# Moving the per-state dt·x·B product of the scan from the Vector engine to GpSimd, with a new semaphore and a two-state lead

A Trainium2 kernel in raw Bass, reviewed for correctness before it was run.

## The reference

~~~python
import numpy as np
import jax
import jax.numpy as jnp
def _softmax(x, axis=-1):
    return jax.nn.softmax(x, axis=axis)
def _gelu(x):
    return jax.nn.gelu(x, approximate=True)
def _silu(x):
    return jax.nn.silu(x)
def _sigmoid(x):
    return jax.nn.sigmoid(x)
def _layernorm(x, axis=-1, eps=1e-05):
    m = jnp.mean(x, axis=axis, keepdims=True)
    v = jnp.var(x, axis=axis, keepdims=True)
    return (x - m) / jnp.sqrt(v + eps)
def _scatter_add(tgt, idx, src, axis=0):
    return tgt.at[idx].add(src)
def _segment_sum(src, seg, n):
    return jax.ops.segment_sum(src, seg, n)
kernel_name = 'mk_prb_d1_jaxref_r8_4913ad'
def setup_inputs(seed: int=0):
    np.random.seed(seed)
    _w = jnp.asarray
    def _L0_attn_setup():
        import jax, jax.numpy as jnp
        import numpy as np
        def soft_clamp(x, lo, hi, sharpness):
            c = (hi + lo) / 2.0
            r = (hi - lo) / 2.0
            xn = (x - c) / (r + 1e-08)
            return jnp.tanh(xn * sharpness) / sharpness * r + c
        key = jax.random.key(seed)
        ks = jax.random.split(key, 7)
        B, L, D, N = (2, 256, 128, 16)
        x = jax.random.normal(ks[0], (B, L, D), dtype=jnp.float32)
        Wdt = jax.random.normal(ks[1], (D, D), dtype=jnp.float32) * 0.02
        bdt = jnp.full((D,), -2.0, dtype=jnp.float32)
        WB = jax.random.normal(ks[2], (N, D), dtype=jnp.float32) * (1.0 / np.sqrt(D))
        WC = jax.random.normal(ks[3], (N, D), dtype=jnp.float32) * (1.0 / np.sqrt(D))
        A_log = jax.random.normal(ks[4], (D, N), dtype=jnp.float32) * 0.1
        Dp = jnp.full((D,), 0.1, dtype=jnp.float32)
        return {'x': x, 'Wdt': Wdt, 'bdt': bdt, 'WB': WB, 'WC': WC, 'A_log': A_log, 'Dp': Dp}
    _L0_attn_in = _L0_attn_setup()
    def _L0_ffn_setup():
        import jax, jax.numpy as jnp
        import numpy as np
        H = 128
        E = 64
        K = 8
        G = 8
        TOPK_GROUP = 4
        I_MOE = 64
        I_SHARED = 256
        SCALE = 2.5
        def relu2(x):
            return jnp.square(jax.nn.relu(x))
        def _route(xf, router_w, correction_bias):
            T = xf.shape[0]
            logits = xf @ router_w.T
            scores = jax.nn.sigmoid(logits)
            sfc = scores + correction_bias[None, :]
            grp = sfc.reshape(T, G, E // G)
            top2, _ = jax.lax.top_k(grp, 2)
            group_scores = top2.sum(-1)
            _, gidx = jax.lax.top_k(group_scores, TOPK_GROUP)
            gmask = jnp.zeros((T, G), sfc.dtype).at[jnp.arange(T)[:, None], gidx].set(1.0)
            emask = jnp.repeat(gmask, E // G, axis=1)
            masked = jnp.where(emask > 0, sfc, 0.0)
            _, tidx = jax.lax.top_k(masked, K)
            tw = jnp.take_along_axis(scores, tidx, axis=1)
            tw = tw / (tw.sum(-1, keepdims=True) + 1e-20)
            return (tidx, tw * SCALE)
        key = jax.random.key(seed)
        ks = jax.random.split(key, 7)
        x = jax.random.normal(ks[0], (2, 128, H), dtype=jnp.float32)
        router_w = jax.random.normal(ks[1], (E, H), dtype=jnp.float32) * 0.02
        correction_bias = jax.random.normal(ks[2], (E,), dtype=jnp.float32) * 0.01
        up_w = jax.random.normal(ks[3], (E, H, I_MOE), dtype=jnp.float32) * 0.02
        down_w = jax.random.normal(ks[4], (E, I_MOE, H), dtype=jnp.float32) * 0.02
        shared_up_w = jax.random.normal(ks[5], (H, I_SHARED), dtype=jnp.float32) * 0.02
        shared_down_w = jax.random.normal(ks[6], (I_SHARED, H), dtype=jnp.float32) * 0.02
        return {'x': x, 'router_w': router_w, 'correction_bias': correction_bias, 'up_w': up_w, 'down_w': down_w, 'shared_up_w': shared_up_w, 'shared_down_w': shared_down_w}
    _L0_ffn_in = _L0_ffn_setup()
    _d = {'L0_attn_x': _L0_attn_in['x'], 'L0_attn_Wdt': _L0_attn_in['Wdt'], 'L0_attn_bdt': _L0_attn_in['bdt'], 'L0_attn_WB': _L0_attn_in['WB'], 'L0_attn_WC': _L0_attn_in['WC'], 'L0_attn_A_log': _L0_attn_in['A_log'], 'L0_attn_Dp': _L0_attn_in['Dp'], 'L0_ffn_router_w': _L0_ffn_in['router_w'], 'L0_ffn_correction_bias': _L0_ffn_in['correction_bias'], 'L0_ffn_up_w': _L0_ffn_in['up_w'], 'L0_ffn_down_w': _L0_ffn_in['down_w'], 'L0_ffn_shared_up_w': _L0_ffn_in['shared_up_w'], 'L0_ffn_shared_down_w': _L0_ffn_in['shared_down_w']}
    _x0 = _d['L0_attn_x']
    _d['L0_attn_x'] = jax.random.normal(jax.random.fold_in(jax.random.key(seed), 1), (2, 2048, 128), dtype=_x0.dtype)
    del _x0
    return _d
def reference(L0_attn_x, L0_attn_Wdt, L0_attn_bdt, L0_attn_WB, L0_attn_WC, L0_attn_A_log, L0_attn_Dp, L0_ffn_router_w, L0_ffn_correction_bias, L0_ffn_up_w, L0_ffn_down_w, L0_ffn_shared_up_w, L0_ffn_shared_down_w):
    def _L0_attn_ref(x, Wdt, bdt, WB, WC, A_log, Dp):
        import jax, jax.numpy as jnp
        import numpy as np
        def soft_clamp(x, lo, hi, sharpness):
            c = (hi + lo) / 2.0
            r = (hi - lo) / 2.0
            xn = (x - c) / (r + 1e-08)
            return jnp.tanh(xn * sharpness) / sharpness * r + c
        dt = soft_clamp(jax.nn.softplus(x @ Wdt.T + bdt), 0.001, 0.1, 0.5)
        B_param = x @ WB.T
        C_param = x @ WC.T
        A = -jnp.exp(soft_clamp(A_log, -5.0, 5.0, 0.5))
        dt_A = soft_clamp(dt[..., None] * A[None, None], -8.0, 8.0, 0.5)
        dA = jnp.exp(dt_A)
        dB = dt[..., None] * B_param[:, :, None, :]
        dA_t = jnp.moveaxis(dA, 1, 0)
        dB_t = jnp.moveaxis(dB, 1, 0)
        x_t = jnp.moveaxis(x, 1, 0)
        C_t = jnp.moveaxis(C_param, 1, 0)
        h0 = jnp.zeros(x.shape[:1] + (x.shape[2], A.shape[1]), dtype=jnp.float32)
        def step(h, inp):
            dAt, dBt, xt, Ct = inp
            h = dAt * h + dBt * xt[..., None]
            h_norm = jnp.sqrt(jnp.sum(h * h, axis=(1, 2), keepdims=True))
            scale = jnp.minimum(20.0 / (h_norm + 1e-08), 1.0)
            h = h * scale
            y = jnp.einsum('bdn,bn->bd', h, Ct) + Dp * xt
            return (h, y)
        _, ys = jax.lax.scan(step, h0, (dA_t, dB_t, x_t, C_t))
        return jnp.moveaxis(ys, 0, 1)
    def _L0_ffn_ref(x, router_w, correction_bias, up_w, down_w, shared_up_w, shared_down_w):
        import jax, jax.numpy as jnp
        import numpy as np
        H = 128
        E = 64
        K = 8
        G = 8
        TOPK_GROUP = 4
        I_MOE = 64
        I_SHARED = 256
        SCALE = 2.5
        def relu2(x):
            return jnp.square(jax.nn.relu(x))
        def _route(xf, router_w, correction_bias):
            T = xf.shape[0]
            logits = xf @ router_w.T
            scores = jax.nn.sigmoid(logits)
            sfc = scores + correction_bias[None, :]
            grp = sfc.reshape(T, G, E // G)
            top2, _ = jax.lax.top_k(grp, 2)
            group_scores = top2.sum(-1)
            _, gidx = jax.lax.top_k(group_scores, TOPK_GROUP)
            gmask = jnp.zeros((T, G), sfc.dtype).at[jnp.arange(T)[:, None], gidx].set(1.0)
            emask = jnp.repeat(gmask, E // G, axis=1)
            masked = jnp.where(emask > 0, sfc, 0.0)
            _, tidx = jax.lax.top_k(masked, K)
            tw = jnp.take_along_axis(scores, tidx, axis=1)
            tw = tw / (tw.sum(-1, keepdims=True) + 1e-20)
            return (tidx, tw * SCALE)
        B, S, Hd = x.shape
        xf = x.reshape(-1, Hd)
        T = xf.shape[0]
        tidx, tw = _route(xf.astype(jnp.float32), router_w, correction_bias)
        combine = jnp.zeros((T, E), xf.dtype).at[jnp.arange(T)[:, None], tidx].add(tw.astype(xf.dtype))
        def body(acc, ew):
            wu, wd, c = ew
            return (acc + c[:, None] * (relu2(xf @ wu) @ wd), None)
        routed, _ = jax.lax.scan(body, jnp.zeros_like(xf), (up_w, down_w, combine.T))
        shared = relu2(xf @ shared_up_w) @ shared_down_w
        return (routed + shared).reshape(B, S, Hd)
    x = L0_attn_x
    xn = _layernorm(x, axis=-1)
    x = x + _L0_attn_ref(xn, L0_attn_Wdt, L0_attn_bdt, L0_attn_WB, L0_attn_WC, L0_attn_A_log, L0_attn_Dp) + _L0_ffn_ref(xn, L0_ffn_router_w, L0_ffn_correction_bias, L0_ffn_up_w, L0_ffn_down_w, L0_ffn_shared_up_w, L0_ffn_shared_down_w)
    return x
_drawn_inputs = setup_inputs
def setup_inputs(seed=0):
    import zlib
    import numpy as np
    out = dict(_drawn_inputs(seed))
    spreads = {'L0_attn_bdt': (-2.0, 0.2), 'L0_attn_Dp': (0.10000000149011612, 0.6)}
    factors = {'L0_ffn_router_w': 8.0,
     'L0_ffn_correction_bias': 8.0,
     'L0_ffn_up_w': 8.0,
     'L0_ffn_down_w': 8.0,
     'L0_ffn_shared_up_w': 4.821,
     'L0_ffn_shared_down_w': 4.444,
     'L0_attn_A_log': 4.056}
    for name, (base, spread) in spreads.items():
        noise = np.random.default_rng([zlib.crc32(name.encode()), seed]).standard_normal(out[name].shape)
        drawn = base * np.exp(spread * noise) if base else spread * noise
        out[name] = jnp.asarray(drawn.astype(out[name].dtype))
    for name, factor in factors.items():
        out[name] = (out[name] * factor).astype(out[name].dtype)
    return out
~~~

## The kernel before

This version passed the check below.

Parts that the change does not touch are left out, as marked.

~~~python
from contextlib import ExitStack
import numpy as np
import concourse.bass as bass
from concourse import mybir
F32 = mybir.dt.float32
F32R = mybir.dt.float32r
BF16 = mybir.dt.bfloat16
I32 = mybir.dt.int32
ALU = mybir.AluOpType
ACT = mybir.ActivationFunctionType
AX = mybir.AxisListType
P = 128
NORM_LIMIT = 20.0
SAFE_SQUARE = NORM_LIMIT * NORM_LIMIT * 0.99
DT_MID, DT_HALF = (0.1 + 0.001) / 2, (0.1 - 0.001) / 2
def layer_program(nc, x_in, wdt_in, bdt_in, wb_in, wc_in, alog_in, dp_in, rw_in, cbias_in,
                  up_in, down_in, sup_in, sdown_in, out):
    BATCH, SEQ, D = x_in.shape
    N = wb_in.shape[0]
    E, _, I = up_in.shape
    SH = sup_in.shape[1]
    T = BATCH * SEQ
    CT = 512
    NCH = T // CT
    CPB = SEQ // CT
    KB = CT // P
    PAIRS = E // 2
    SHP = SH // P
    SLOTS = PAIRS + SHP
    QUARTERS = 4
    G, TOPG = 8, 4
    BUFS = 4
    SBUFS = 4
    COPIES = 4
    GCOPIES = 1 if COPIES == 1 else 2
    PAD = 1024
    LAG = 3
    EG = E // G
# ... lines 39 to 44 left out
    kept = nc.dram_tensor("rest_kept_dram", (P, T), F32).ap()
    bc_dram = nc.dram_tensor("bc_dram", (NCH, COPIES, N * 2 * CT + PAD), F32).ap()
    gate_dram = nc.dram_tensor("gate_dram", (NCH, GCOPIES, E * CT + PAD), F32).ap()
# ... lines 48 to 53 left out
    with ExitStack() as ctx:
        def sb(name, shape, dt=F32):
            return ctx.enter_context(nc.sbuf_tensor(name, shape, dt))
        def sem(name):
            return ctx.enter_context(nc.semaphore(name))
# ... lines 59 to 69 left out
        halves = sb("halves", [P, KB])
        dt_all, dtx_all = sb("dt_all", [P, T]), sb("dtx_all", [P, T])
        bc_all = sb("bc_all", [2 * N, T])
        x_hi, x_lo = sb("x_hi", [P, 2 * CT], F32R), sb("x_lo", [P, 2 * CT], F32R)
# ... lines 74 to 93 left out
        gate_rows = sb("gate_rows", [P, SBUFS, 2, CT])
        bc_rows = sb("bc_rows", [P, BUFS, 2, CT])
        b_rows, c_rows = bc_rows[:, :, 0, :], bc_rows[:, :, 1, :]
        hsq = sb("hsq", [P, 2, CT], BF16)
        carry = sb("carry", [P, N])
# ... lines 99 to 107 left out
        PARTS = [(0, 1, P), (1, 1, 2 * N), (2, P // E, E)]
# ... lines 109 to 113 left out
        QW = E * I // QUARTERS
        up_raw = [dtx_all[:, QW * (q + 1):QW * (q + 2)] for q in range(QUARTERS - 1)] + [dt_all[:, 2 * QW:3 * QW]]
        small = dt_all[:, 0:2 * P].rearrange("p (a k) -> p a k", a=2)
        sup_raw = dt_all[:, 3 * P:3 * P + SH]
        alog = dt_all[:, 1024:1024 + N]
        th = dt_all[:, 1088:1088 + N]
        ea = dt_all[:, 1152:1152 + N]
        def bank(name, banks=1):
            return ctx.enter_context(nc.psum_tensor(name, [P, banks * CT], F32))
        U = [bank("U0"), bank("U1")]
        DC = [bank("DC0"), bank("DC1")]
        DN = bank("DN", 2)
        GR = bank("GR")
        M = bank("M")
        w_small, w_late, w_sdown = sem("w_small"), sem("w_late"), sem("w_sdown")
        w_up = [sem(f"w_up{q}") for q in range(QUARTERS)]
        w_down = [sem(f"w_down{q}") for q in range(QUARTERS)]
        const_ready, pool_init = sem("const_ready"), sem("pool_init")
        wt_ready, proj_ready, up_high, up_split, act_init, dve_init = (
            sem("wt_ready"), sem("proj_ready"), sem("up_high"), sem("up_split"), sem("act_init"), sem("dve_init"))
        x_loaded, xr_loaded, stored = sem("x_loaded"), sem("xr_loaded"), sem("stored")
        dve_prep, pool_prep, act_prep = sem("dve_prep"), sem("pool_prep"), sem("act_prep")
        var_ready, rstd_ready, xn_ready = sem("var_ready"), sem("rstd_ready"), sem("xn_ready")
        xt_done, xhi_ready, xlo_ready = sem("xt_done"), sem("xhi_ready"), sem("xlo_ready")
        z_done, z_copied, sp_ready, th_ready, dt_ready, dtx_ready = (
            sem("z_done"), sem("z_copied"), sem("sp_ready"), sem("th_ready"),
            sem("dt_ready"), sem("dtx_ready"))
        bc_done, bc_ready, bc_stored = sem("bc_done"), sem("bc_ready"), sem("bc_stored")
        lg_done, lg_copied, lgt_done, sig_exp = sem("lg_done"), sem("lg_copied"), sem("lgt_done"), sem("sig_exp")
        log_done = sem("log_done")
        sig_one, sig_ready, sfc_ready = sem("sig_one"), sem("sig_ready"), sem("sfc_ready")
        cc_ready, ct_done, gate_ready, gate_stored = sem("cc_ready"), sem("ct_done"), sem("gate_ready"), sem("gate_stored")
        sig_log, root_ready, rootq_ready, roots_done, wsum_ready, wroot_ready = (
            sem("sig_log"), sem("root_ready"), sem("rootq_ready"), sem("roots_done"), sem("wsum_ready"), sem("wroot_ready"))
        up_done, gated_done, relu_done, sq_done, down_done = (
            sem("up_done"), sem("gated_done"), sem("relu_done"), sem("sq_done"), sem("down_done"))
        tanh_done, exp_done, db_done, scan_done = (
            sem("tanh_done"), sem("exp_done"), sem("db_done"), sem("scan_done"))
        ym_done, yacc_done, carry_done, hsq_done, norm_done = (
            sem("ym_done"), sem("yacc_done"), sem("carry_done"), sem("hsq_done"), sem("norm_done"))
        zpos_ready, rest_begun = sem("zpos_ready"), sem("rest_begun")
        dn_copied, rest_done, rest_kept, s_rest = sem("dn_copied"), sem("rest_done"), sem("rest_kept"), sem("s_rest")
        g_loaded = [sem(f"g_loaded{j}") for j in range(SBUFS)]
        b_loaded = [sem(f"b_loaded{j}") for j in range(BUFS)]
        ot_ready, ot_done, res_ready, gmax_done = (
            sem("ot_ready"), sem("ot_done"), sem("res_ready"), sem("gmax_done"))
        g_end, flag_ready = sem("g_end"), sem("flag_ready")
        ot_begun = sem("ot_begun")
        passed = sem("passed")
        s_step_dve = sem("s_step_dve")
        s_col, s_bc, s_exp, s_ss, s_norm, s_sqrt, s_ot, s_otd, s_res, s_store, s_xr = (
            sem("s_col"), sem("s_bc"), sem("s_exp"), sem("s_ss"), sem("s_norm"),
            sem("s_sqrt"), sem("s_ot"), sem("s_otd"), sem("s_res"), sem("s_store"), sem("s_xr"))
        def wait(eng, s, value):
            if not isinstance(value, int) or value > 0:
                eng.wait_ge(s, value)
        def alone(eng):
            eng.sem_inc(passed, 1)
        def act_at(slot):
            return act[:, slot % 3, :] if slot < PAIRS else (wexp[:, :] if slot == PAIRS else zt[:, :])
        def sl(c):
            return bass.ds(c * CT, CT)
        def par(c):
            return bass.ds((c % 2) * CT, CT)
        DVE_PREP = 21
        POOL_PREP = 2
        class Chain:
            def __init__(self, eng, s, base):
                self.eng, self.s, self.base, self.n = eng, s, base, 0
            def then(self, ins):
                ins.then_inc(self.s, 1)
                self.n += 1
            def wait(self, by_itself=False):
                wait(self.eng, self.s, self.base + self.n)
                if by_itself:
                    alone(self.eng)
        def carries(c, n):
            full = c - c // CPB
            return N * full + (n + 1 if (c + 1) % CPB else 0)
        def wait_read(eng, c, slot):
            if slot < 0:
                c, slot = c - 1, slot + SLOTS
            if slot < PAIRS:
                wait(eng, gated_done, c * PAIRS + slot + 1)
            else:
                wait(eng, relu_done, c * SHP + slot - PAIRS + 1)
        block = ctx.enter_context(nc.Block())
        @block.sync
        def _(sp):
            sp.dma_start(xs[:, :, :], x_chunk(0)).then_inc(x_loaded, 16)
            sp.dma_start(small[:, 0, :], wdt_in).then_inc(w_small, 16)
            sp.dma_start(small[0:N, 1, :], wb_in).then_inc(w_small, 16)
            sp.dma_start(small[N:2 * N, 1, :], wc_in).then_inc(w_small, 16)
            sp.dma_start(small[2 * N:2 * N + E, 1, :], rw_in).then_inc(w_small, 16)
            for q in range(QUARTERS):
                e0, e1 = q * E // QUARTERS, (q + 1) * E // QUARTERS
                sp.dma_start(up_raw[q].rearrange("p (e i) -> p e i", i=I),
                             up_in[e0:e1].rearrange("e h i -> h e i")).then_inc(w_up[q], 16)
# ... lines 212 to 214 left out
            def x_in_time(c, first, last):
                if not first:
                    wait(sp, stored, 16 * (c - 1))
                    alone(sp)
                    sp.dma_start(xr[:, :, :], x_chunk(c - 1)).then_inc(xr_loaded, 16)
                if not last:
                    sp.wait_ge(xn_ready, c + 1)
                    alone(sp)
                    sp.dma_start(xs[:, :, :], x_chunk(c + 1)).then_inc(x_loaded, 16)
            def store_rest(c):
                sp.wait_ge(rest_done, c + 1)
                alone(sp)
                sp.dma_start(kept[:, sl(c)], rest[:, par(c)]).then_inc(rest_kept, 16)
            def store_result(c):
                sp.wait_ge(res_ready, c + 1)
                alone(sp)
                sp.dma_start(out_chunk(c), res[:, :, :]).then_inc(stored, 16)
            def rows(c, n, first):
                j = n % BUFS
                if n == 0:
                    sp.wait_ge(bc_stored, 32 * (c + 1))
                    alone(sp)
                if not first or n >= BUFS:
                    sp.wait_ge(scan_done, c * N + n - BUFS + 1)
                if n == BUFS:
                    sp.wait_ge(ym_done, c * N + 1)
                elif not first or n > BUFS:
                    sp.wait_ge(yacc_done, c * (N - 1) + n - BUFS + (1 if n < BUFS else 0))
                alone(sp)
                for r in range(COPIES):
                    part = slice(r * P // COPIES, (r + 1) * P // COPIES)
                    sp.dma_start(bc_rows[part, j, :, :], bc_rows_of(c)[r:r + 1, n].broadcast_to([P // COPIES, 2, CT])
                                 ).then_inc(b_loaded[j], 16)
            def gates_in(c, i):
                k = c * (PAIRS // 2) + i
# ... lines 250 to 261 left out
            def transfers(c, first, last):
                for n in range(N):
                    if n == 0:
                        x_in_time(c, first, last)
                    if n == BUFS + 4 and not first:
                        store_rest(c - 1)
                        store_result(c - 1)
# ... lines 269 to 285 left out
            with sp.If(safe == 0):
                with sp.Fori(0, NCH) as c:
                    sp.dma_start(rest[:, 0:CT], kept[:, sl(c)]).then_inc(s_rest, 16)
                    sp.dma_start(xr[:, :, :], x_chunk(c)).then_inc(s_xr, 16)
                    sp.wait_ge(s_res, c + 1)
# ... lines 291 to 295 left out
        def _(pool):
            g = nc.gpsimd
            n_init = [0]
            def init(ins):
                ins.then_inc(pool_init, 1)
                n_init[0] += 1
                pool.wait_ge(pool_init, n_init[0])
            init(g.memset(ident[:, :], 0.0))
            init(g.affine_select(out=ident[:, :], in_=ident[:, :], compare_op=ALU.not_equal, fill=1.0,
# ... lines 305 to 307 left out
            def prep(pc, slot):
                chain = chains["p"]
                if slot == 1:
                    pool.wait_ge(var_ready, pc + 1)
                    alone(pool)
                    chain.then(g.tensor_scalar(vare[:, :], mv[:, :, 1], 1e-5, None, ALU.add))
                    chain.wait(True)
                    g.tensor_tensor(rstd[:, :], vare[:, :], halves[:, :], ALU.pow).then_inc(rstd_ready, 1)
                if slot == 7:
                    pool.wait_ge(xlo_ready, pc + 1)
                    pool.wait_ge(xhi_ready, pc + 1)
                    alone(pool)
                    chain.then(g.tensor_tensor(xt[:, :], x_hi[:, par(pc)].bitcast(F32),
                                               x_lo[:, par(pc)].bitcast(F32), ALU.add))
                if slot == 15:
                    pool.wait_ge(zpos_ready, pc + 1)
                    pool.wait_ge(log_done, pc + 1)
                    g.tensor_tensor(poly[:, :], poly[:, :], zpos[:, :], ALU.add).then_inc(sp_ready, 1)
                if slot == 25:
                    pool.wait_ge(wsum_ready, pc + 1)
                    g.tensor_tensor(wroot[:, :], wsum[:, :], halves[:, :], ALU.pow).then_inc(wroot_ready, 1)
                if slot == 14:
                    pool.wait_ge(sig_ready, pc + 1)
                    alone(pool)
                    g.tensor_tensor(sfc[:, :, :], sig[:, :, :], cbias[:, :].unsqueeze(1).broadcast_to([P, KB, E]),
                                    ALU.add).then_inc(sfc_ready, 1)
                if slot == 19:
                    pool.wait_ge(dt_ready, pc + 1)
                    alone(pool)
                    g.tensor_tensor(dtx_all[:, sl(pc)], dt_all[:, sl(pc)], xt[:, :], ALU.mult).then_inc(dtx_ready, 1)
                if slot == 30:
                    if not isinstance(pc, int) or pc > 1:
                        pool.wait_ge(rest_kept, 16 * (pc - 1))
                        alone(pool)
                    g.tensor_tensor(rest[:, par(pc)], xt[:, :], dp[:, 0:1].broadcast_to([P, CT]),
                                    ALU.mult).then_inc(rest_begun, 1)
            def split_up(q):
                cols = slice(q * E * I // QUARTERS, (q + 1) * E * I // QUARTERS)
                pool.wait_ge(up_high, q + 1)
                g.tensor_tensor(up_lo[:, cols], up_raw[q], up_hi[:, cols].bitcast(F32),
                                ALU.subtract).then_inc(up_split, 1)
            def out_begin(c):
                wait(pool, yacc_done, (c + 1) * (N - 1))
                pool.wait_ge(rest_begun, c + 1)
                alone(pool)
                g.tensor_tensor(ot[:, :], rest[:, par(c)], yacc[:, :], ALU.add).then_inc(ot_begun, 1)
            def out_end(c, last=False):
                pool.wait_ge(dn_copied, c + 1)
                pool.wait_ge(ot_begun, c + 1)
                alone(pool)
                if not last:
                    g.tensor_tensor(ot[:, :], ot[:, :], zt[:, :], ALU.add).then_inc(ot_ready, 1)
                g.tensor_tensor(rest[:, par(c)], rest[:, par(c)], zt[:, :], ALU.add).then_inc(rest_done, 1)
            def main(c, slot):
                n = slot // 2 - 1
                if slot % 2 == 0 and 1 <= n < N:
                    pool.wait_ge(ym_done, c * N + n + 1)
                    wait(pool, yacc_done, c * (N - 1) + n - 1)
                    g.tensor_tensor(yacc[:, :], yacc[:, :], c_rows[:, n % BUFS, :], ALU.add).then_inc(yacc_done, 1)
            chains = {}
            def chunk(c, first, last):
                if not last:
                    chains["p"] = Chain(pool, pool_prep, (c + 1) * POOL_PREP)
                for slot in range(SLOTS):
                    if slot == 0 and not first:
                        out_begin(c - 1)
                    if first and slot in (2, 6, 10):
                        split_up(1 + (slot - 2) // 4)
                    if slot == 3 and not first:
                        out_end(c - 1)
                    main(c, slot)
                    if not last:
                        prep(c + 1, slot)
                assert last or chains["p"].n == POOL_PREP, chains["p"].n
            chains["p"] = Chain(pool, pool_prep, 0)
            for slot in range(SLOTS):
                if slot == 17:
                    pool.wait_ge(w_late, 5 * 16)
                prep(0, slot)
            chunk(0, True, False)
            for c in range(1, NCH - 1):
                chunk(c, False, False)
            chunk(NCH - 1, False, True)
            out_begin(NCH - 1)
            out_end(NCH - 1, True)
        @block.scalar
        def _(act_e):
            a = nc.scalar
            act_e.dma_start(alog, alog_in).then_inc(w_late, 16)
            act_e.dma_start(sup_raw, sup_in).then_inc(w_late, 16)
            act_e.dma_start(bdt[:, :], col(bdt_in)).then_inc(w_late, 16)
            act_e.dma_start(dp[:, :], col(dp_in)).then_inc(w_late, 16)
            act_e.dma_start(cbias[:, :], cbias_in.rearrange("(a e) -> a e", a=1).broadcast_to([P, E])).then_inc(w_late, 16)
            def constants():
                act_e.wait_ge(w_late, 5 * 16)
                a.activation(th, alog, ACT.Tanh, scale=0.1).then_inc(act_init, 1)
                act_e.wait_ge(act_init, 1)
                a.activation(ea, th, ACT.Exp, scale=10.0).then_inc(act_init, 1)
                a.activation(sup_hi[:, :], sup_raw, ACT.Copy).then_inc(act_init, 1)
            act_e.wait_ge(wt_ready, 2)
            for part in PARTS:
                i = a.activation(proj_part(proj_hi, *part), transposed(*part), ACT.Copy)
            i.then_inc(proj_ready, 1)
            def prep(pc, slot):
                if slot == 6:
                    act_e.wait_ge(xt_done, pc + 1)
                    alone(act_e)
                    a.activation(x_hi[:, par(pc)], M[:, :], ACT.Copy).then_inc(xhi_ready, 1)
                if slot == 9:
                    act_e.wait_ge(lg_done, pc + 1)
                    a.activation(logit[:, :], M[:, :], ACT.Copy).then_inc(lg_copied, 1)
                if slot == 11:
                    act_e.wait_ge(lgt_done, pc + 1)
# ... lines 421 to 425 left out
                if slot == 13:
                    act_e.wait_ge(z_done, pc + 1)
                    wait(act_e, sp_ready, pc)
                    if not isinstance(pc, int) or pc > 1:
                        act_e.wait_ge(rest_done, pc - 1)
                    a.activation(zt[:, :], M[:, :], ACT.Identity, bias=bdt[:, 0:1]).then_inc(z_copied, 1)
# ... lines 432 to 450 left out
                if slot == 16:
                    act_e.wait_ge(bc_done, pc + 1)
                    alone(act_e)
                    a.activation(bc_all[:, sl(pc)], M[0:2 * N, :], ACT.Copy).then_inc(bc_ready, 1)
                    act_e.wait_ge(bc_ready, pc + 1)
                    alone(act_e)
                    for w in range(2):
                        act_e.dma_start(bc_rows_of(pc)[:, :, w, :].rearrange("r n t -> n r t"),
                                        bc_all[w * N:(w + 1) * N, sl(pc)].unsqueeze(1).broadcast_to([N, COPIES, CT])
                                        ).then_inc(bc_stored, 16)
                if slot == 17:
# ... lines 462 to 464 left out
                if slot == 18:
                    act_e.wait_ge(th_ready, pc + 1)
                    alone(act_e)
                    a.activation(dt_all[:, sl(pc)], zt[:, :], ACT.Identity, scale=2.0 * DT_HALF,
                                 bias=dtmid[:, 0:1]).then_inc(dt_ready, 1)
                if slot == 27:
# ... lines 471 to 477 left out
            def main(c, slot):
                n = slot // 2
                if n < N and slot % 2 == 0:
                    wait(act_e, ym_done, c * N + n - 1)
                    wait(act_e, hsq_done, c * N + n - 1)
                    if c or n > 1:
                        cc_, nn_ = (c, n - 2) if n > 1 else (c - 1, N + n - 2)
                        wait(act_e, carry_done, carries(cc_, nn_))
                    a.activation(DC[n % 2][:, :], dt_all[:, sl(c)], ACT.Tanh, scale=a16[:, n:n + 1]).then_inc(tanh_done, 1)
                if n < N and slot % 2 == 1:
                    act_e.wait_ge(tanh_done, c * N + n + 1)
                    a.activation(DC[n % 2][:, :], DC[n % 2][:, :], ACT.Exp, scale=16.0).then_inc(exp_done, 1)
                if slot:
                    square(c, slot - 1)
                if slot % 2 == 1 and 1 <= n <= N:
                    state(c, n - 1)
            def state(c, n):
# ... lines 495 to 499 left out
            def square(c, slot):
                s = c * SLOTS + slot
                if slot < PAIRS:
                    act_e.wait_ge(gated_done, c * PAIRS + slot + 1)
                else:
                    act_e.wait_ge(up_done, s + 1)
                    act_e.wait_ge(sq_done, s - 1)
# ... lines 507 to 517 left out
            def chunk(c, first, last):
                for slot in range(SLOTS):
                    if slot == 3 and not first:
                        dn_copy(c - 1)
                    if slot == 0:
                        act_e.wait_ge(dt_ready, c + 1)
                        if not first:
                            square(c - 1, SLOTS - 1)
                    main(c, slot)
                    if not last:
                        prep(c + 1, slot)
            for slot in range(SLOTS):
# ... lines 530 to 555 left out
        def _(dve):
# ... lines 557 to 560 left out
            def constants(slot):
# ... lines 562 to 567 left out
                if slot == 8:
                    dve.wait_ge(act_init, 3)
                    v.tensor_tensor(sup_lo[:, :], sup_raw, sup_hi[:, :].bitcast(F32), ALU.subtract)
                    v.tensor_scalar(a16[:, :], ea, -1.0 / 16, None, ALU.mult).then_inc(dve_init, 1)
                if slot == 12:
                    dve.wait_ge(up_high, 1)
# ... lines 574 to 578 left out
            RECIP_AT = {12: [0, 1], 13: [2, 3]}
            def prep(pc, slot):
# ... lines 581 to 593 left out
                if slot == 3:
                    dve.wait_ge(rstd_ready, pc + 1)
                    wait(dve, lgt_done, pc)
                    for k in range(KB):
                        i = v.tensor_scalar(xn[:, k, :], xs[:, k, :], mv[:, k, 0:1], rstd[:, k:k + 1],
                                            ALU.subtract, ALU.mult)
                    i.then_inc(xn_ready, 1)
                if slot == 7:
# ... lines 602 to 619 left out
                if slot == 16:
                    op(v.tensor_tensor, t2b[:, :, :], t2b[:, :, :], t2c[:, :, :], ALU.max)
                    dve.wait_ge(rootq_ready, 2 * pc + 1)
                    v.tensor_tensor(rootq[:, :, :], rootq[:, :, :], sig1[:, :, :], ALU.mult).then_inc(roots_done, 1)
                if slot == 16.5:
                    ch.wait()
# ... lines 626 to 637 left out
                if slot == 18.5:
                    op(v.memset, gtop[:, :, TOPG:], 3.0e38)
                    dve.wait_ge(rootq_ready, 2 * pc + 2)
                    v.tensor_tensor(root[:, :, :], root[:, :, :], rootq[:, :, :], ALU.mult).then_inc(roots_done, 1)
                if slot == 19:
                    ch.wait(True)
# ... lines 644 to 650 left out
                if slot == 20:
                    op(v.tensor_tensor, masked[:, :, :].rearrange("p k (g e) -> p (k g) e", g=G), sfc_g,
                       dup(g1c[:, :], EG), ALU.mult)
                if slot == 20.5:
                    op(v.tensor_scalar, masked[:, :, :], masked[:, :, :], 0.0, None, ALU.add)
                if slot in (21, 21.5):
                    ch.wait(True)
                    for k in range(KB // 2) if slot == 21 else range(KB // 2, KB):
                        i = v.max(top8[:, k, :], masked[:, k, :])
                    ch.then(i)
                if slot in (22, 22.5):
                    ch.wait(True)
                    for k in range(KB // 2) if slot == 22 else range(KB // 2, KB):
                        i = v.match_replace(out=picked[:, k, :], in_to_replace=top8[:, k, :],
                                            in_values=masked[:, k, :], imm_value=-3.0e38)
# ... lines 666 to 668 left out
                if slot == 23.5:
                    op(v.tensor_tensor, masked[:, :, :], picked[:, :, :], sig[:, :, :], ALU.mult)
                if slot == 24:
                    op(v.tensor_reduce, wsum[:, :], masked[:, :, :], axis=AX.X, op=ALU.add)
                    dve.wait_ge(roots_done, 2 * pc + 2)
                    wait(dve, ct_done, pc)
                    ch.then(v.tensor_tensor(cc[:, :, :].rearrange("p k (h s) -> p k s h", h=2),
                                            picked[:, :, :].rearrange("p k (s h) -> p k s h", h=2),
                                            root[:, :, :].rearrange("p k (s h) -> p k s h", h=2), ALU.mult))
                if slot == 24.5:
                    ch.wait()
                    v.tensor_scalar(wsum[:, :], wsum[:, :], 1e-20, 1 / 2.5, ALU.add, ALU.mult).then_inc(wsum_ready, 1)
                if slot == 26:
                    dve.wait_ge(wroot_ready, pc + 1)
                    v.tensor_tensor(cc[:, :, :], cc[:, :, :], wroot[:, :].unsqueeze(2).broadcast_to([P, KB, E]),
                                    ALU.mult).then_inc(cc_ready, 1)
            def mul(c, slot):
                k = c * PAIRS + slot
# ... lines 687 to 690 left out
                v.scalar_tensor_tensor(out=relu[:, slot % 2, :], in0=U[slot % 2][:, :], scalar=0.0,
                                       in1=gate_rows[:, k // 2 % SBUFS, slot % 2, :],
                                       op0=ALU.max, op1=ALU.mult).then_inc(gated_done, 1)
            def ymul(c, n):
                dve.wait_ge(scan_done, c * N + n + 1)
                dve.wait_ge(b_loaded[n % BUFS], 16 * COPIES * (c * (N // BUFS) + n // BUFS + 1))
                if n == 0:
                    wait(dve, ot_begun, c)
                dst = c_rows[:, n % BUFS, :] if n else yacc[:, :]
                v.tensor_tensor(dst, DC[n % 2][:, :], c_rows[:, n % BUFS, :], ALU.mult).then_inc(ym_done, 1)
            def norms(c):
                dve.wait_ge(norm_done, (c + 1) * N)
                v.tensor_reduce(gmax[:, c:c + 1], GR[0:1, :], axis=AX.X, op=ALU.max).then_inc(gmax_done, 1)
            def result(c):
                dve.wait_ge(ot_done, c + 1)
                dve.wait_ge(xr_loaded, 16 * (c + 1))
                v.tensor_tensor(res[:, :, :], M[:, :].rearrange("p (k d) -> p k d", k=KB), xr[:, :, :],
                                ALU.add).then_inc(res_ready, 1)
            chains = {}
            def chunk(c, first, last):
                if not last:
                    chains["v"] = Chain(dve, dve_prep, (c + 1) * DVE_PREP)
                for slot in range(SLOTS):
                    n = slot // 2
                    if slot == 0:
                        dve.wait_ge(dtx_ready, c + 1)
                    if 1 <= slot <= PAIRS:
                        mul(c, slot - 1)
                    if slot % 2 == 0 and 1 <= n <= N:
                        ymul(c, n - 1)
                    if slot == 3 and not first:
                        norms(c - 1)
                    if not last:
                        prep(c + 1, slot - 0.5)
                    if slot == 5 and not first:
                        result(c - 1)
                    if slot % 2 == 0 and n < N:
                        b = b_rows[:, n % BUFS, :]
                        dve.wait_ge(b_loaded[n % BUFS], 16 * COPIES * (c * (N // BUFS) + n // BUFS + 1))
                        v.tensor_tensor(b, dtx_all[:, sl(c)], b, ALU.mult).then_inc(db_done, 1)
                    if slot % 2 == 1 and n < N:
                        dve.wait_ge(db_done, c * N + n + 1)
                        dve.wait_ge(exp_done, c * N + n + 1)
                        initial = 0.0
                        if c % CPB:
                            dve.wait_ge(carry_done, carries(c - 1, n))
                            initial = carry[:, n:n + 1]
                        v.tensor_tensor_scan(DC[n % 2][:, :], DC[n % 2][:, :], b_rows[:, n % BUFS, :], initial,
                                             ALU.mult, ALU.add).then_inc(scan_done, 1)
                    if not last:
                        prep(c + 1, slot)
                assert last or chains["v"].n == DVE_PREP, chains["v"].n
            chains["v"] = Chain(dve, dve_prep, 0)
            for slot in range(SLOTS):
                prep(0, slot - 0.5)
                prep(0, slot)
                constants(slot)
            chunk(0, True, False)
            for c in range(1, NCH - 1):
                chunk(c, False, False)
            chunk(NCH - 1, False, True)
            norms(NCH - 1)
            dve.wait_ge(down_done, NCH * SLOTS)
            dve.wait_ge(ot_begun, NCH)
            v.tensor_tensor(ot[:, :], ot[:, :], DN[:, par(NCH - 1)], ALU.add).then_inc(ot_ready, 1)
            result(NCH - 1)
            dve.wait_ge(gmax_done, NCH)
            v.tensor_reduce(gmt[:, :], gmax[:, :], axis=AX.X, op=ALU.max).then_inc(g_end, 1)
            dve.wait_ge(g_end, 1)
            v.tensor_scalar(flag[:, :], gmt[:, :], SAFE_SQUARE, None, ALU.is_lt).then_inc(flag_ready, 1)
            dve.wait_ge(flag_ready, 1)
            safe = dve.value_load(flag[0:1, 0:1])
            with dve.If(safe == 0):
                v.memset(ones[:, :], 1.0)
                v.memset(hs[:, :, :], 0.0).then_inc(s_step_dve, 1)
                STEP = 11
                with dve.Fori(0, SEQ) as t:
# ... lines 768 to 777 left out
                    dve.wait_ge(s_exp, 2 * t + 2)
                    link(v.tensor_tensor(hs[:, :, :], hs[:, :, :], da[:, :, :], ALU.mult))
                    dve.wait_ge(s_bc, t + 1)
                    link(v.tensor_copy(bcs[:, :, :], M[:, 0:4 * N].rearrange("p (b n) -> p b n", b=2)))
                    linked()
                    for b in range(2):
                        link(v.scalar_tensor_tensor(out=hs[:, b, :], in0=bcs[:, b, 0:N], scalar=dtx_all[:, bass.ds(t + b * SEQ, 1)],
                                                    in1=hs[:, b, :], op0=ALU.mult, op1=ALU.add))
                    linked()
                    for b in range(2):
                        i = v.scalar_tensor_tensor(out=junk[:, b, :], in0=hs[:, b, :], scalar=1.0, in1=hs[:, b, :],
                                                   op0=ALU.mult, op1=ALU.mult, accum_out=ss[:, b:b + 1])
                    i.then_inc(s_ss, 1)
                    dve.wait_ge(s_sqrt, t + 1)
# ... lines 792 to 794 left out
                    linked()
                    link(v.tensor_scalar(scl[:, :], scl[:, :], NORM_LIMIT, 1.0, ALU.mult, ALU.min))
                    linked()
                    for b in range(2):
                        link(v.tensor_scalar(hs[:, b, :], hs[:, b, :], scl[:, b:b + 1], None, ALU.mult))
                    linked()
                    for b in range(2):
                        link(v.scalar_tensor_tensor(out=junk[:, b, :], in0=hs[:, b, :], scalar=1.0, in1=bcs[:, b, N:2 * N],
                                                    op0=ALU.mult, op1=ALU.mult, accum_out=ss[:, b:b + 1]))
                    linked()
                    for b in range(2):
                        i = v.tensor_copy(dt_all[:, bass.ds(t + b * SEQ, 1)], ss[:, b:b + 1])
                    assert cnt[0] == STEP, cnt[0]
                with dve.Fori(0, NCH) as c:
                    dve.wait_ge(s_rest, 16 * (c + 1))
                    v.tensor_tensor(ot[:, :], rest[:, 0:CT], dt_all[:, sl(c)], ALU.add).then_inc(s_ot, 1)
                    dve.wait_ge(s_otd, c + 1)
                    dve.wait_ge(s_xr, 16 * (c + 1))
# ... lines 813 to 815 left out
        def _(pe):
# ... lines 817 to 830 left out
            def prep(pc, slot):
                if slot == 6:
                    pe.wait_ge(xn_ready, pc + 1)
                    if not isinstance(pc, int) or pc > 1:
                        pe.wait_ge(res_ready, pc - 1)
                    transposes(lambda k: xn[:, k, :]).then_inc(xt_done, 1)
# ... lines 837 to 859 left out
            def down_mm(c, slot):
                s = c * SLOTS + slot
                pe.wait_ge(sq_done, s + 1)
                w = down[:, slot, :] if slot < PAIRS else sdown[:, slot - PAIRS, :]
                mm(DN[:, par(c)], w, act_at(slot), start=slot == 0, stop=slot == SLOTS - 1).then_inc(down_done, 1)
            def norm(c, n):
# ... lines 866 to 869 left out
            def chunk(c, first, last):
                for slot in range(SLOTS):
                    n = slot // 2
                    if slot == 0:
                        pe.wait_ge(xlo_ready, c + 1)
                    if first and slot % (PAIRS // QUARTERS) == 0 and slot < PAIRS:
                        pe.wait_ge(up_split, slot // (PAIRS // QUARTERS) + 1)
                    wait_read(pe, c, slot - 2)
# ... lines 878 to 935 left out
_INS = ['L0_attn_x', 'L0_attn_Wdt', 'L0_attn_bdt', 'L0_attn_WB', 'L0_attn_WC', 'L0_attn_A_log', 'L0_attn_Dp',
        'L0_ffn_router_w', 'L0_ffn_correction_bias', 'L0_ffn_up_w', 'L0_ffn_down_w', 'L0_ffn_shared_up_w',
        'L0_ffn_shared_down_w']
def kernel(**inputs):
# ... lines 940 to 943 left out
    for name in _INS:
        a = np.ascontiguousarray(inputs[name])
        arrays[f"in_{name}"] = a
        args.append(nc.dram_tensor(f"in_{name}", a.shape, mybir.dt.from_np(a.dtype), kind="ExternalInput").ap())
    out = nc.dram_tensor("out_0", arrays["in_L0_attn_x"].shape, F32, kind="ExternalOutput").ap()
# ... lines 949 to 952 left out
~~~

## The change

The Vector engine carries the expert gating, the scan and the y product, so the change takes the multiplication `dtx * B` off it. GpSimd now does that in-place product for every state `n`, two states ahead of the scan (`LEAD = 2`), and signals `dbp_done`. The scan waits on `dbp_done` in place of `db_done`. `B_POOL` keeps the split between the two engines adjustable.

~~~diff
--- before.py
+++ after.py
@@ -146,10 +146,10 @@
         sig_log, root_ready, rootq_ready, roots_done, wsum_ready, wroot_ready = (
             sem("sig_log"), sem("root_ready"), sem("rootq_ready"), sem("roots_done"), sem("wsum_ready"), sem("wroot_ready"))
         up_done, gated_done, relu_done, sq_done, down_done = (
             sem("up_done"), sem("gated_done"), sem("relu_done"), sem("sq_done"), sem("down_done"))
-        tanh_done, exp_done, db_done, scan_done = (
-            sem("tanh_done"), sem("exp_done"), sem("db_done"), sem("scan_done"))
+        tanh_done, exp_done, db_done, dbp_done, scan_done = (
+            sem("tanh_done"), sem("exp_done"), sem("db_done"), sem("dbp_done"), sem("scan_done"))
         ym_done, yacc_done, carry_done, hsq_done, norm_done = (
             sem("ym_done"), sem("yacc_done"), sem("carry_done"), sem("hsq_done"), sem("norm_done"))
         zpos_ready, rest_begun = sem("zpos_ready"), sem("rest_begun")
         dn_copied, rest_done, rest_kept, s_rest = sem("dn_copied"), sem("rest_done"), sem("rest_kept"), sem("s_rest")
@@ -174,8 +174,10 @@
         def sl(c):
             return bass.ds(c * CT, CT)
         def par(c):
             return bass.ds((c % 2) * CT, CT)
+        B_POOL = [n for n in range(N)]
+        LEAD = 2
         DVE_PREP = 21
         POOL_PREP = 2
         class Chain:
             def __init__(self, eng, s, base):
@@ -357,10 +359,21 @@
                 alone(pool)
                 if not last:
                     g.tensor_tensor(ot[:, :], ot[:, :], zt[:, :], ALU.add).then_inc(ot_ready, 1)
                 g.tensor_tensor(rest[:, par(c)], rest[:, par(c)], zt[:, :], ALU.add).then_inc(rest_done, 1)
+            def inject(c, n):
+                if n >= N:
+                    c, n = c + 1, n - N
+                if c < NCH and n in B_POOL:
+                    b = b_rows[:, n % BUFS, :]
+                    if n < LEAD:
+                        pool.wait_ge(dtx_ready, c + 1)
+                    pool.wait_ge(b_loaded[n % BUFS], 16 * (c * (N // BUFS) + n // BUFS + 1))
+                    g.tensor_tensor(b, dtx_all[:, sl(c)], b, ALU.mult).then_inc(dbp_done, 1)
             def main(c, slot):
                 n = slot // 2 - 1
+                if slot % 2 == 1 and slot < 2 * N:
+                    inject(c, slot // 2 + LEAD)
                 if slot % 2 == 0 and 1 <= n < N:
                     pool.wait_ge(ym_done, c * N + n + 1)
                     wait(pool, yacc_done, c * (N - 1) + n - 1)
                     g.tensor_tensor(yacc[:, :], yacc[:, :], c_rows[:, n % BUFS, :], ALU.add).then_inc(yacc_done, 1)
@@ -383,8 +396,10 @@
             for slot in range(SLOTS):
                 if slot == 17:
                     pool.wait_ge(w_late, 5 * 16)
                 prep(0, slot)
+            for n in range(LEAD):
+                inject(0, n)
             chunk(0, True, False)
             for c in range(1, NCH - 1):
                 chunk(c, False, False)
             chunk(NCH - 1, False, True)
@@ -723,14 +738,17 @@
                     if not last:
                         prep(c + 1, slot - 0.5)
                     if slot == 5 and not first:
                         result(c - 1)
-                    if slot % 2 == 0 and n < N:
+                    if slot % 2 == 0 and n < N and n not in B_POOL:
                         b = b_rows[:, n % BUFS, :]
                         dve.wait_ge(b_loaded[n % BUFS], 16 * COPIES * (c * (N // BUFS) + n // BUFS + 1))
                         v.tensor_tensor(b, dtx_all[:, sl(c)], b, ALU.mult).then_inc(db_done, 1)
                     if slot % 2 == 1 and n < N:
-                        dve.wait_ge(db_done, c * N + n + 1)
+                        if n in B_POOL:
+                            dve.wait_ge(dbp_done, c * len(B_POOL) + B_POOL.index(n) + 1)
+                        else:
+                            dve.wait_ge(db_done, c * (N - len(B_POOL)) + n - sum(m < n for m in B_POOL) + 1)
                         dve.wait_ge(exp_done, c * N + n + 1)
                         initial = 0.0
                         if c % CPB:
                             dve.wait_ge(carry_done, carries(c - 1, n))
~~~

## The check

The check is the build for the chip, then a run in the instruction-level simulator with its race detector on. The run must end, and the outputs must be finite and agree with the reference within bounds. The ways it can end:

A. it passes
B. a data race: two accesses to the same memory (SBUF, PSUM or DRAM) that nothing orders, a PSUM bank conflict among them
C. a semaphore race: a wait that different increments can meet, or an increment or clear that is not ordered with a wait and can change what the wait sees
D. deadlock or hang: instructions wait on each other for ever, whether the build finds the cycle, the simulator stops, or the run times out
E. NaN or inf turns up in an output or on the way
F. wrong values: finite, but they differ from the reference by more than the check allows
G. a read of memory that was never written or still holds another tile's data, or an access out of bounds
H. the build refuses the kernel: no space, an operand or instruction that the hardware rules do not allow, or a check of the builder such as low-precision accumulation
I. the chip stops the program with an error

## The review, before the run

Sizes: T = 4096, CT = 512, NCH = 8, N = 16, BUFS = 4, COPIES = 4, SLOTS = 34.

**b_loaded against bc_rows (highest risk).** The writer of `bc_rows[:, j]` is SP. `rows` issues one DMA per copy, `for r in range(COPIES)`, each covering 32 partitions and each ending in `.then_inc(b_loaded[j], 16)`. One row therefore adds 64 to its semaphore.

The removed Vector path waited for `16 * COPIES * (c * (N // BUFS) + n // BUFS + 1)`, and `ymul` still does. The new `inject` waits for `16 * (c * (N // BUFS) + n // BUFS + 1)`, without `COPIES`.

- c=0, n=0: the wait is 16 and the full row is 64. One DMA of four can release GpSimd, which then reads and writes all 128 partitions. Three of the four DMA writes are not ordered before that access. Any of the four increments might be the one that meets the wait.
- c=0, n=4 (again j=0): the wait is 32 and the semaphore already holds 64 from row 0. Nothing of the new row is awaited.
- c=7, n=12: the wait is 512 and the full count is 2048. The gap grows with every trip.

Another path might order the two. SP issues row n=4 after `scan_done >= 1` and `ym_done >= 1`. GpSimd reaches `inject(0, 4)` in slot 5, after `ym_done >= 2` in slot 4. Both follow the old use of the slot, but nothing orders the DMA's landing against GpSimd. `dtx_ready` is awaited only for n < 2 and does not concern the DMA. The Vector engine no longer waits on `b_loaded` before the scan, and `ymul` does so only after the scan.

The in-place product thus conflicts with the incoming DMA as read against write and as write against write. If GpSimd goes first, the raw B row lands over the product and the scan uses B without dt·x. The lead of two states may let the data land in time in one run, but that is no ordering. The Trainium skill's page "DMA: Bandwidth & Descriptors" also says that a count filled by several DMAs in flight does not show which bytes have landed.

**dbp_done counts.** The prologue injects n = 0, 1. Each chunk's odd slots 1..31 inject n = 2..17, with 16 and 17 carried to the next chunk and dropped when `c < NCH` fails. That makes 16 per chunk, in order. The scan waits for `c * 16 + n + 1`. Safe.

**db_done.** No one increments it now, and no one waits on it, because `B_POOL` holds every n. Safe.

**Reuse of b after the scan.** The next row's DMA waits for `scan_done` of n-4, which follows `dbp_done`, so the old product is protected. Safe.

**dtx_all.** GpSimd writes it in slot 19, and `inject` waits for `dtx_ready` at n = 0 and 1. Later states follow in program order. Safe.

**Deadlock.** Take even the strongest wait. `inject(c, 16)` in slot 29 needs row 0 of the next chunk. That row needs `scan_done` and `yacc_done` for n = 12, finished by slot 26. Injecting n=k+2 in slot 2k+1 needs yacc of k-2 from slot 2k-2. The scan of k+2 is in Vector slot 2k+5. No cycle is visible in the lines shown, and the weak wait blocks even less.

**Build and operands.** The operands are fp32 SBUF tensors starting at partition 0, with equal 512-wide shapes and no PSUM. GpSimd may run this. One extra semaphore is added. Safe.

**Numerics.** The fp32 product is the same, on another engine.

Least trust: the threshold in `inject`'s wait on `b_loaded[n % BUFS]`. The detector should name either the unordered DMA and GpSimd accesses to `bc_rows`, or the wait that several DMAs can meet. From n=4 on, old increments alone meet the wait, which is a plain data race.

A 0.02, B 0.53, C 0.31, D 0.02, E 0.02, F 0.06, G 0.03, H 0.01, I 0.00

Forecast: B

## The result

The version failed with a semaphore race.

~~~text
SemaphoreRace: Pool (I-1783) waits for semaphore $183 b_loaded0 >= 16, which can be met by SP (I-72) (incremented it to 16) and also by SP (I-75) (incremented it to 64): on hardware the wait may pass after either.
~~~

## The repair

A later version passed the same check. Against the failing version:

~~~diff
--- before.py
+++ after.py
@@ -361,19 +361,19 @@
                     g.tensor_tensor(ot[:, :], ot[:, :], zt[:, :], ALU.add).then_inc(ot_ready, 1)
                 g.tensor_tensor(rest[:, par(c)], rest[:, par(c)], zt[:, :], ALU.add).then_inc(rest_done, 1)
             def inject(c, n):
                 if n >= N:
                     c, n = c + 1, n - N
                 if c < NCH and n in B_POOL:
                     b = b_rows[:, n % BUFS, :]
                     if n < LEAD:
                         pool.wait_ge(dtx_ready, c + 1)
-                    pool.wait_ge(b_loaded[n % BUFS], 16 * (c * (N // BUFS) + n // BUFS + 1))
+                    pool.wait_ge(b_loaded[n % BUFS], 16 * COPIES * (c * (N // BUFS) + n // BUFS + 1))
                     g.tensor_tensor(b, dtx_all[:, sl(c)], b, ALU.mult).then_inc(dbp_done, 1)
             def main(c, slot):
                 n = slot // 2 - 1
                 if slot % 2 == 1 and slot < 2 * N:
                     inject(c, slot // 2 + LEAD)
                 if slot % 2 == 0 and 1 <= n < N:
                     pool.wait_ge(ym_done, c * N + n + 1)
                     wait(pool, yacc_done, c * (N - 1) + n - 1)
                     g.tensor_tensor(yacc[:, :], yacc[:, :], c_rows[:, n % BUFS, :], ALU.add).then_inc(yacc_done, 1)
~~~

## Why

**The fault.** The wait that `inject` places before its product is too small by the factor `COPIES`:

`pool.wait_ge(b_loaded[n % BUFS], 16 * (c * (N // BUFS) + n // BUFS + 1))`

SP fills one slot of `bc_rows` with `COPIES = 4` DMAs. The loop `for r in range(COPIES):` in `rows` issues one DMA per 32 partitions, and each ends in `.then_inc(b_loaded[j], 16)`. A complete row therefore adds 64. The Vector wait that `n not in B_POOL` now skips and the untouched wait in `ymul` both use `16 * COPIES * (...)`.

**How the message comes about.** For `b_loaded0`, n must be a multiple of `BUFS = 4`. The formula gives 16 only when c = 0 and n // 4 = 0, so the wait in the message is that of `inject(0, 0)`, GpSimd's first call in `for n in range(LEAD):`.

Row 0 of chunk 0 is loaded by four DMAs on `b_loaded0`. The message has SP's I-72 raising it to 16 and I-75 raising it to 64. Four consecutive numbers and counts from 16 to 64 fit the four copies of that row.

Nothing orders the completion of these four. Any one of them can supply the first 16, so a wait for 16 does not identify which quarter of the partitions has landed. The product that follows reads and writes all 128 partitions of `b`. That ambiguity is what the tool reports as a semaphore race.

**Later trips.** The same line gets worse by count. At c = 0, n = 4 it waits for 32. By then GpSimd has waited for `ym_done` of 2 in slot 4, and `ymul(0, 0)` had itself waited for 64, so row 0 alone meets the wait. The new row's DMAs are then not awaited at all. Only the report for `inject(0, 0)` is shown, so how later trips would be reported is not known.

**The repair.** Its one changed line multiplies the threshold by `COPIES`. The wait for `inject(0, 0)` becomes 64, which is the sum of all four increments, so it can pass only after the last of them, in whatever order they arrive.

No later increment can fill the count early. The next row for slot 0, n = 4, is issued after SP's `scan_done` wait of 1. That scan waits for `dbp_done`, which GpSimd increments only after this wait and its product. The same chain holds for each slot: the row for n + 4 waits for the scan of n, which waits for the product of n.

The threshold thus equals all that can have been issued on that semaphore by then, and the order from DMA to product is real. The repair cures the fault and does not merely silence the check.

**Lines with no part in it.** `B_POOL`, `LEAD`, the `dbp_done` counts, the `dtx_ready` wait, the calls to `inject` in `main` and the prologue, and the scan's new wait all stand unchanged in the version that passed.

**Not settled.** The evidence does not show whether the failing run's product actually touched a slot with a copy still missing. It does not show what its output values would have been, or whether a data race would also have been reported had the run continued.

## On a chip

Yes, it could do harm: GpSimd may multiply B rows that have not landed, or a late DMA may overwrite the product, and the scan would then use wrong values without any error. This rests on the code's counts and on the Trainium skill's "DMA: Bandwidth & Descriptors", which says that a semaphore shared by DMAs in flight can reach a value before a given DMA has landed and that stale data was seen on trn2 this way. Whether it happens in a given run depends on timing, and no chip run is shown.

## The review in hindsight

The review found the line, the missing `COPIES` and the 16 against 64, and wrote that "Any of the four increments might be the one that meets the wait". That is the reported fault, almost word for word, yet the forecast was B.

The step that went wrong is the closing one: "From n=4 on, old increments alone meet the wait, which is a plain data race." The count is right, but it concerns a later trip, and the question was how the version fails first.

GpSimd's program order settles which trip comes first. `for n in range(LEAD): inject(0, n)` runs before `chunk(0, True, False)`, so `inject(0, 0)` with its threshold of 16 is met long before `inject(0, 4)` in slot 5. At that first wait no old increments exist. There are only four DMAs with no order among them, each able to bring the count to 16. A wait that different increments can meet is case C by its own wording.

The review's own bullet for c=0, n=0 contained this. Ranking it ahead of the n=4 bullet would have favoured C. It would not have proved C, since the same bullet also names unordered accesses, but the wait runs before the product and the report is about the wait.

The remaining checks, on `dbp_done` counts, slot reuse, `dtx_all` and deadlock, agree with the repaired version passing with those lines unchanged.

## What to carry to other kernels

When a buffer's consumer moves to another engine, compare its new wait with the wait it replaces and with every other wait on the same semaphore, factor by factor. Where several DMAs fill one buffer on one semaphore, the threshold has to be the sum of all their increments, earlier fills included, because a smaller value does not say which part has landed. Check also that no later fill on that semaphore can be issued before the wait passes. To tell how such a fault is reported first, take the first executed wait: if any of several unordered increments can meet it, a semaphore race is a likely first report there, even when later trips would be plain data races.
